# A change to a kernel

A Trainium2 kernel in raw Bass. Each change is traced through the code before it is run; then its result is given, and at the end why.

## The inputs

From the reference program:

~~~python
kernel_name = 'mk_adj_preln_d1_adj_r2_0c1687'
_drawn_inputs = setup_inputs
def setup_inputs(seed: int=0):
    np.random.seed(seed)
    _w = jnp.asarray
    def _rec_inputs():
        import jax
        import jax.numpy as jnp
        _gk = jax.random.key(seed)
        x = 7.22e-05 + 1 * jax.random.normal(jax.random.fold_in(_gk, 1), (8, 1024, 128), jnp.float32)
        _w = (1.0 + jnp.arange(1024, dtype=jnp.float32)) ** (-0.5)
        _w = _w / _w.mean()
        _pij = jnp.clip(0.015625 * _w[:, None] * _w[None, :], 0.0, 1.0)
        _a = jax.random.uniform(jax.random.fold_in(_gk, 2), (8, 1024, 1024)) < _pij
        adj = _a.astype(jnp.int32)
        return (x, adj)
    x, adj = _rec_inputs()
    def _L0_gnn_setup():
        import jax, jax.numpy as jnp
        import numpy as np
        B, N, IN_F, OUT_F = (32, 512, 128, 128)
        ALPHA = 0.2
        NEG_INF = -9000000000000000.0
        key = jax.random.key(seed)
        k1, k2, k3, k4 = jax.random.split(key, 4)
        h = jax.random.normal(k1, (B, N, IN_F), dtype=jnp.float32)
        adj = jax.random.randint(k2, (B, N, N), 0, 2, dtype=jnp.int32)
        W = jax.random.normal(k3, (OUT_F, IN_F), dtype=jnp.float32) * 0.05
        a = jax.random.normal(k4, (1, 2 * OUT_F), dtype=jnp.float32) * 0.05
        return {'h': h, 'adj': adj, 'W': W, 'a': a}
    _L0_gnn_all = _L0_gnn_setup()
    _L0_gnn_in = {k: v for k, v in _L0_gnn_all.items() if k in ('W', 'a')}
    del _L0_gnn_all
    return {'x': x, 'adj': adj, 'L0_gnn_W': _L0_gnn_in['W'], 'L0_gnn_a': _L0_gnn_in['a']}
def setup_inputs(seed=0):
    import zlib
    import numpy as np
    out = dict(_drawn_inputs(seed))
    spreads = {}
    factors = {'L0_gnn_a': 4.715}
    for name, (base, spread) in spreads.items():
        noise = np.random.default_rng([zlib.crc32(name.encode()), seed]).standard_normal(out[name].shape)
        drawn = base * np.exp(spread * noise) if base else spread * noise
        out[name] = jnp.asarray(drawn.astype(out[name].dtype))
    for name, factor in factors.items():
        out[name] = (out[name] * factor).astype(out[name].dtype)
    return out
~~~

## The kernel

This version passes the check below. Parts that the changes do not touch are left out, as marked.

~~~python
import concourse.bass as bass
from concourse import mybir
from contextlib import ExitStack
FP32 = mybir.dt.float32
BF16 = mybir.dt.bfloat16
I32 = mybir.dt.int32
ALU = mybir.AluOpType
ACT = mybir.ActivationFunctionType
AX = mybir.AxisListType
def graph_attention_kernel(nc, x, adj, w, a, out):
    BATCHES, N, D = x.shape
    P = 128
    TILES = N // P
    HT = TILES // 2
    HN = N // 2
    UW = D + 2
    NW = D + 1
    ALPHA = 0.2
    EPS = 1e-5
    CONSTANTS = 7
    LARGE = 2.0 ** 90
# ... lines 22 to 24 left out
    FACTOR = 1.0 - ALPHA
    WH_FILLS = ((0, 3), (3, 6), (6, 8))
    NO_EDGE = -9e15
    FILLS = 4 + len(WH_FILLS)
    x_t = x.rearrange("b (t p) d -> b p t d", p=P)
    out_t = out.rearrange("b (t p) d -> b p t d", p=P)
    adj_t = adj.rearrange("b (t p) j -> b p t j", p=P)
    ctx = ExitStack()
    with ctx:
        def sb(name, shape, dt=FP32):
            return ctx.enter_context(nc.sbuf_tensor(name, shape, dt))
        def sem(name):
            return ctx.enter_context(nc.semaphore(name))
        adj_rows = sb("adj_rows", [P, 4, HT, N], I32)
        weights = sb("weights", [P, 2, TILES, HN])
        xs = sb("xs", [P, BATCHES, TILES * D])
        xn = sb("xn", [P, TILES * D])
        stats = sb("stats", [P, TILES, 6])
        mean_var = sb("mean_var", [P, TILES, 2])
# ... lines 44 to 47 left out
        g_row = sb("g_row", [P, 2, N])
# ... lines 49 to 51 left out
        num = sb("num", [P, 2, HT, NW])
        rden = sb("rden", [P, 2, HT])
        y = sb("y", [P, 2, HT * D])
        ey = sb("ey", [P, 2, HT * D])
        res = sb("res", [P, 2, HT * D])
# ... lines 57 to 64 left out
        var = sb("var", [P, TILES])
        rstd = sb("rstd", [P, TILES])
        neg_half = sb("neg_half", [P, TILES])
        eps = sb("eps", [P, TILES])
        sjmax = sb("sjmax", [P, 1])
        m_all = sb("m_all", [P, 1])
        shift = sb("shift", [P, 2])
        shift_f = sb("shift_f", [P, 2])
        smax = sb("smax", [P, BATCHES])
        smax_all = sb("smax_all", [P, 1])
        unsafe = sb("unsafe", [P, 1], I32)
        adjT = [ctx.enter_context(nc.psum_tensor(f"adjT{i}", [P, 2, HN], BF16)) for i in range(4)]
        nump = [ctx.enter_context(nc.psum_tensor(f"nump{i}", [P, 512], FP32)) for i in range(2)]
        prep = [ctx.enter_context(nc.psum_tensor(f"prep{i}", [P, 512], FP32)) for i in range(2)]
        def dma_sems(name, n):
            return [sem(f"{name}{i}") for i in range(n)]
        zeroed, ident_ready, consts_ready = sem("zeroed"), sem("ident_ready"), sem("consts_ready")
# ... lines 82 to 88 stand in the diff
        prep_filled = sem("prep_filled")
        prep_drained = sem("prep_drained")
        hsum_ready = sem("hsum_ready")
        sjmax_ready, m_ready, shift_ready = sem("sjmax_ready"), sem("m_ready"), sem("shift_ready")
        m_filled = sem("m_filled")
        cols_ready = sem("cols_ready")
        v_ready = sem("v_ready")
        edges_ready = sem("edges_ready")
        adjT_ready = sem("adjT_ready")
        weighted = sem("weighted")
        num_summed = sem("num_summed")
        num_copied = sem("num_copied")
# ... lines 101 to 106 stand in the diff
        gen_e = weights[:, 1, 0:2].rearrange("p a i -> p (a i)")
        gen_mask = weights[:, 1, 2:4].rearrange("p a i -> p (a i)")
        gen_off = weights[:, 1, 4:6].rearrange("p a i -> p (a i)")
        gen_p = weights[:, 1, 6:8].rearrange("p a i -> p (a i)")
        gen_pT = weights[:, 0, 0:2].rearrange("p a i -> p (a i)")
        sj_row = g_row[:, 0]
# ... lines 113 to 117 left out
        gen_stats, gen_mean_var, gen_var = sem("gen_stats"), sem("gen_mean_var"), sem("gen_var")
        gen_rstd, gen_xn = sem("gen_rstd"), sem("gen_xn")
        gen_hT_filled, gen_hT = sem("gen_hT_filled"), sem("gen_hT")
        gen_wh_filled, gen_wh = sem("gen_wh_filled"), sem("gen_wh")
        gen_sj_filled, gen_sj = sem("gen_sj_filled"), sem("gen_sj")
        gen_adj_loaded = sem("gen_adj_loaded")
        gen_chain = sem("gen_chain")
        gen_max_ready, gen_p_ready = sem("gen_max_ready"), sem("gen_p_ready")
        gen_pT_filled, gen_pT_ready = sem("gen_pT_filled"), sem("gen_pT_ready")
# ... lines 127 to 132 left out
        def fixed(n):
            return n, n % 2, n // 2
        def looped(k, c):
            return 2 * k + c, c % 2, k + c // 2
        def wait(eng, semaphore, count):
            if not isinstance(count, int) or count > 0:
                eng.wait_ge(semaphore, count)
# ... lines 140 to 151 left out
        def schedule(eng, first, second, prologue, epilogue=None, after_loop=None):
            prologue()
            first(fixed(0), fixed(1), prep=True, prev=False)
            with eng.Fori(0, LOOPS) as k:
                for c in range(2):
                    second(looped(k, c), looped(k, c + 1), looped(k, c + 2))
                    first(looped(k, c + 1), looped(k, c + 2), prep=True, prev=True)
            if after_loop:
                after_loop()
            second(fixed(BATCHES - 2), fixed(BATCHES - 1), None)
            first(fixed(BATCHES - 1), None, prep=False, prev=True)
            second(fixed(BATCHES - 1), None, None)
            if epilogue:
                epilogue()
        def x_of(n, t0, t1):
            return xs[:, bass.ds(n, 1), t0 * D:t1 * D].rearrange("p o f -> p (o f)")
        def tiles(ap):
            return ap.rearrange("p (t d) -> p t d", d=D)
        def spread(ap, n):
            return ap.unsqueeze(2).to_broadcast([P, n, D])
        def next_of(b):
# ... lines 173 to 181 stand in the diff
            def store(n, half):
                sp.wait_ge(res_ready, 2 * n + half + 1)
# ... lines 184 to 199 stand in the diff
            def second(b, after, ahead):
                if ahead:
                    for half in range(2):
                        sp.wait_ge(edges_ready, 8 * b[0] + 4 * half + 4)
# ... lines 204 to 212 stand in the diff
                             ).then_inc(gen_adj_loaded, 16)
                sp.wait_ge(gen_res_ready, r + 1)
                sp.dma_start(out_t[bass.ds(n, 1), :, t:t + 1, :].rearrange("o p t d -> p (o t d)"), gen_res
                             ).then_inc(small_moves[0], 16)
            def general_end():
                sp.wait_ge(small_moves[0], 16 * (BATCHES + 1 + BATCHES * TILES))
# ... lines 219 to 231 stand in the diff
                                        ALU.mult).then_inc(v_ready, 1)
            def divide(n, half):
                pool.wait_ge(rden_ready, 2 * n + half + 1)
                nc.gpsimd.tensor_tensor(tiles(y[:, half]), num[:, half, :, 0:D], spread(rden[:, half], HT),
                                        ALU.mult).then_inc(y_ready, 1)
            def residual(n, half):
                pool.wait_ge(elu_ready, 2 * n + half + 1)
                pool.wait_ge(small_moves[half], 16 * (n + 1))
                nc.gpsimd.tensor_tensor(res[:, half], ey[:, half], x_of(n, half * HT, (half + 1) * HT),
                                        ALU.add).then_inc(res_ready, 1)
            def prologue():
                nc.gpsimd.memset(ident[:, :], 0.0).then_inc(zeroed, 1)
                nc.gpsimd.memset(ones[:, :], 1.0).then_inc(consts_ready, 1)
                nc.gpsimd.memset(neg_half[:, :], -0.5).then_inc(consts_ready, 1)
                nc.gpsimd.memset(eps[:, :], EPS).then_inc(consts_ready, 1)
                nc.gpsimd.memset(shift_f[:, 0:1], -1.0).then_inc(consts_ready, 1)
                nc.gpsimd.memset(shift_f[:, 1:2], FACTOR).then_inc(consts_ready, 1)
                nc.gpsimd.memset(wh[:, :, UW:UW + 1], 1.0).then_inc(consts_ready, 1)
                nc.gpsimd.memset(tiny_row[:, :, D:D + 1], TINY * N).then_inc(consts_ready, 1)
                pool.wait_ge(zeroed, 1)
                nc.gpsimd.affine_select(out=ident[:, :], in_=ident[:, :], compare_op=ALU.not_equal, fill=1.0,
                                        base=0, pattern=[[-1, P]], channel_multiplier=1).then_inc(ident_ready, 1)
# ... lines 254 to 261 stand in the diff
                    divide(b[0] - 1, 1)
                    residual(b[0] - 1, 1)
                if prep:
                    scale_rows(*next_of(b))
# ... lines 266 to 277 stand in the diff
                pool.wait_ge(gen_var, n + 1)
                nc.gpsimd.tensor_tensor(rstd[:, :], var[:, :], neg_half[:, :], ALU.pow).then_inc(gen_rstd, 1)
# ... lines 280 to 290 stand in the diff
            def drain_wh(n, par):
                for i, (t0, t1) in enumerate(WH_FILLS):
                    f = 2 + i
                    act.wait_ge(prep_filled, FILLS * n + f + 1)
                    src = prep[(par + f) % 2][:, 0:(t1 - t0) * UW].rearrange("p (t c) -> p t c", c=UW)
                    done = nc.scalar.activation(wh[:, t0:t1, 0:UW], src, ACT.Copy)
                    if t1 == TILES:
                        wait(act, num_copied, 4 * (n - 1))
                        o = (t1 - t0) * UW + 2
# ... lines 300 to 320 stand in the diff
                                     scale=LARGE).then_inc(edges_ready, 1)
            def exp_of_negative_part(n, half):
                act.wait_ge(y_ready, 2 * n + half + 1)
                nc.scalar.activation(ey[:, half], y[:, half], ACT.Relu, scale=-1.0).then_inc(neg_ready, 1)
                act.wait_ge(neg_ready, 2 * n + half + 1)
# ... lines 326 to 358 stand in the diff
                    mark_edges(after, 1, 1)
                    mark_edges(after, 1, 2)
# ... lines 361 to 367 stand in the diff
                    act.wait_ge(gen_hT_filled, 2 * n + half + 1)
                    nc.scalar.activation(hT[:, half * HN:(half + 1) * HN], prep[half][:, :], ACT.Relu).then_inc(gen_hT, 1)
                for i, (t0, t1) in enumerate(WH_FILLS):
                    act.wait_ge(gen_wh_filled, len(WH_FILLS) * n + i + 1)
                    src = adjT[i].bitcast(FP32).rearrange("p a i -> p (a i)")[:, 0:(t1 - t0) * UW]
                    nc.scalar.activation(wh[:, t0:t1, 0:UW], src.rearrange("p (t c) -> p t c", c=UW), ACT.Copy
# ... lines 374 to 378 left out
            def general_tile(n, r, t):
# ... lines 380 to 382 left out
                for half in range(2):
                    act.wait_ge(gen_pT_filled, 2 * r + half + 1)
                    nc.scalar.activation(gen_pT[:, half * HN:(half + 1) * HN], prep[half][:, :], ACT.Copy
                                         ).then_inc(gen_pT_ready, 1)
                act.wait_ge(gen_y_ready, r + 1)
                nc.scalar.activation(gen_ey, gen_y, ACT.Relu, scale=-1.0).then_inc(gen_neg, 1)
                act.wait_ge(gen_neg, r + 1)
                nc.scalar.activation(gen_ey, gen_ey, ACT.Exp, scale=-1.0).then_inc(gen_ey_ready, 1)
# ... lines 391 to 416 stand in the diff
                                        apply_absolute_value=True)
                nc.vector.tensor_reduce(sjmax[:, :], wh[:, :, 1], AX.X, ALU.max).then_inc(sjmax_ready, 1)
            def score_shift(n, par):
                dve.wait_ge(m_filled, n + 1)
                nc.vector.tensor_reduce(m_all[:, :], prep[(par + FILLS - 1) % 2][:, 0:P], AX.X, ALU.max
                                        ).then_inc(m_ready, 1)
                dve.wait_ge(m_ready, n + 1)
                wait(dve, prep_drained, FILLS * n)
                nc.vector.tensor_scalar(shift[:, :], shift_f[:, :], m_all[:, 0:1], None, ALU.mult).then_inc(shift_ready, 1)
            def edge_weights(b, half, g):
                n, par, _ = b
                q = 8 * n + 4 * half + g
                if g == 0:
                    dve.wait_ge(prep_drained, FILLS * n + FILLS - 1 + half)
                dve.wait_ge(adjT_ready, q + 1)
                for jj in range(2):
                    jt = 2 * g + jj
                    done = nc.vector.scalar_tensor_tensor(
# ... lines 435 to 441 stand in the diff
                    wait(dve, y_ready, 2 * n + half)
                src = nump[pair][:, 0:2 * NW].rearrange("p (t c) -> p t c", c=NW)
# ... lines 444 to 489 stand in the diff
                    aggregate()
                if after:
                    edge_weights(after, 0, 1)
# ... lines 493 to 506 stand in the diff
                dve.wait_ge(smax_filled, 1)
                nc.vector.tensor_reduce(smax_all[:, :], prep[0][:, 0:P], AX.X, ALU.max).then_inc(smax_known, 1)
                dve.wait_ge(smax_known, 1)
                nc.vector.tensor_scalar(unsafe[:, :], smax_all[:, :], SAFE_SCORE, None, ALU.is_gt).then_inc(unsafe_ready, 1)
            schedule(dve, first, second, prologue, epilogue, choose_path)
# ... lines 512 to 517 stand in the diff
                dve.wait_ge(gen_stats, n + 1)
                nc.vector.memset(gen_scratch[:, :], 0.0)
                for t in range(TILES):
                    last = nc.vector.bn_aggr(mean_var[:, t], stats[:, t])
                last.then_inc(gen_mean_var, 1)
                dve.wait_ge(gen_rstd, n + 1)
                for t in range(TILES):
                    last = nc.vector.tensor_scalar(xn[:, t * D:(t + 1) * D], x_of(n, t, t + 1), mean_var[:, t, 0:1],
                                                   rstd[:, t:t + 1], ALU.subtract, ALU.mult)
                last.then_inc(gen_xn, 1)
            def general_tile(n, r, t):
# ... lines 529 to 531 left out
                nc.vector.tensor_scalar(gen_e, sj_row, wh[:, t, 0:1], None, ALU.add).then_inc(gen_chain, 1)
                chained(1)
                nc.vector.scalar_tensor_tensor(gen_e, gen_e, ALPHA, gen_e, ALU.mult, ALU.max).then_inc(gen_chain, 1)
# ... lines 535 to 547 left out
                nc.vector.tensor_scalar(gen_y, nump[0][:, 0:D], gen_inv[:, 0:1], None, ALU.mult).then_inc(gen_y_ready, 1)
                dve.wait_ge(gen_ey_ready, r + 1)
                nc.vector.scalar_tensor_tensor(gen_ey, gen_ey, -1.0, gen_y, ALU.add, ALU.max).then_inc(gen_elu, 1)
                dve.wait_ge(gen_elu, r + 1)
                dve.wait_ge(small_moves[0], 16 * (BATCHES + 1 + r))
                nc.vector.tensor_tensor(gen_res, gen_ey, x_of(n, t, t + 1), ALU.add).then_inc(gen_res_ready, 1)
            general_path(dve, general_batch, general_tile)
        @block.tensor
        def _(pe):
            def open_fill(n, f):
                wait(pe, prep_drained, FILLS * n + f - 1)
            def fill_hT(n, par, half):
                pe.wait_ge(xn_ready, 2 * n + half + 1)
                open_fill(n, half)
                for t in range(HT):
                    last = nc.tensor.transpose(prep[(par + half) % 2][:, t * P:(t + 1) * P],
                                               xn[:, (half * HT + t) * D:(half * HT + t + 1) * D], ident[:, :])
                last.then_inc(prep_filled, 1)
            def fill_wh(n, par, i):
# ... lines 567 to 573 stand in the diff
                                            start=True, stop=True)
                if t1 == TILES:
                    pe.wait_ge(hsum_ready, n + 1)
                    last = nc.tensor.matmul(bank[:, (t1 - t0) * UW:(t1 - t0 + 1) * UW], hsum_wide[:, :], u[:, :],
                                            start=True, stop=True)
                last.then_inc(prep_filled, 1)
            def fill_m(n, par):
                pe.wait_ge(sjmax_ready, n + 1)
                nc.tensor.transpose(prep[(par + FILLS - 1) % 2][:, 0:P], sjmax[:, 0:1].to_broadcast([P, P]),
                                    ident[:, :]).then_inc(m_filled, 1)
            def fill_si(n, par, half):
# ... lines 585 to 588 left out
                for t in range(HT):
                    last = nc.tensor.transpose(prep[(par + f) % 2][:, t * P:(t + 1) * P],
                                               wh[:, half * HT + t, 0:1].to_broadcast([P, P]), ident[:, :])
                last.then_inc(prep_filled, 1)
            def transpose_group(b, half, g):
                q = 8 * b[0] + 4 * half + g
                pe.wait_ge(edges_ready, q + 1)
                wait(pe, weighted, q - 3)
                for jj in range(2):
                    jt = 2 * g + jj
                    for t in range(HT):
# ... lines 600 to 618 stand in the diff
                pe.wait_ge(ident_ready, 2)
                nc.tensor.transpose(nump[0][:, 0:D], w_rows[:, :], ident[:, :])
# ... lines 621 to 632 stand in the diff
                transpose_group(fixed(0), 0, 2)
                transpose_group(fixed(0), 0, 3)
# ... lines 635 to 665 stand in the diff
                nc.tensor.transpose(prep[0][:, 0:P], smax_all[:, 0:1].to_broadcast([P, P]), ident[:, :]
                                    ).then_inc(smax_filled, 1)
            schedule(pe, first, second, prologue, after_loop=spread_smax)
            def general_batch(n):
                pe.wait_ge(gen_xn, n + 1)
                for half in range(2):
                    for t in range(HT):
                        last = nc.tensor.transpose(prep[half][:, t * P:(t + 1) * P],
                                                   xn[:, (half * HT + t) * D:(half * HT + t + 1) * D], ident[:, :])
                    last.then_inc(gen_hT_filled, 1)
                pe.wait_ge(gen_hT, 2 * n + 2)
                for i, (t0, t1) in enumerate(WH_FILLS):
                    bank = adjT[i].bitcast(FP32).rearrange("p a i -> p (a i)")
                    for t in range(t0, t1):
                        last = nc.tensor.matmul(bank[:, (t - t0) * UW:(t - t0 + 1) * UW], hT[:, t * P:(t + 1) * P],
                                                u[:, :], start=True, stop=True)
                    last.then_inc(gen_wh_filled, 1)
                pe.wait_ge(gen_wh, len(WH_FILLS) * (n + 1))
                for half in range(2):
                    for t in range(HT):
                        last = nc.tensor.transpose(prep[half][:, t * P:(t + 1) * P],
                                                   wh[:, half * HT + t, 1:2].to_broadcast([P, P]), ident[:, :])
                    last.then_inc(gen_sj_filled, 1)
            def general_tile(n, r, t):
                pe.wait_ge(gen_sj, 2 * n + 2)
                pe.wait_ge(gen_p_ready, r + 1)
                for half in range(2):
                    for jj in range(HT):
                        jt = half * HT + jj
                        last = nc.tensor.transpose(prep[half][:, jj * P:(jj + 1) * P], gen_p[:, jt * P:(jt + 1) * P],
# ... lines 696 to 698 left out
                for jt in range(TILES):
                    last = nc.tensor.matmul(nump[0][:, 0:D], gen_pT[:, jt * P:(jt + 1) * P], wh[:, jt, 2:2 + D],
# ... lines 701 to 717 left out
~~~

## The check

Each version is built for the chip and then run in the instruction-level simulator with its race detector on. The run must end, and the outputs must be finite and agree with the reference within bounds. A version can fail by a data race, a semaphore race, a deadlock, NaN or inf, wrong values, a read of memory that it has not written, or a refusal by the build. The simulator fills memory that was never written with NaN and refuses most reads of bytes that still belong to an earlier tile.

## Change 1, to the kernel above

~~~diff
--- before.py
+++ after.py
@@ -82,7 +82,8 @@
         setup_products = sem("setup_products")
         u_ready = sem("u_ready")
         adj_loaded = dma_sems("adj_loaded", 4)
-        x_loaded = dma_sems("x_loaded", 3)
+        adj_head_loaded = sem("adj_head_loaded")
+        x_loaded = dma_sems("x_loaded", 4)
         stats_ready, mean_var_ready = sem("stats_ready"), sem("mean_var_ready")
         var_ready, rstd_ready = sem("var_ready"), sem("rstd_ready")
         xn_ready = sem("xn_ready")
@@ -101,6 +102,8 @@
         rden_ready, y_ready, neg_ready = sem("rden_ready"), sem("y_ready"), sem("neg_ready")
         ey_ready, elu_ready, res_ready = sem("ey_ready"), sem("elu_ready"), sem("res_ready")
         small_moves = dma_sems("small_moves", 2)
+        last_pair_stored = sem("last_pair_stored")
+        warmed = sem("warmed")
         smax_ready, smax_filled, smax_known = sem("smax_ready"), sem("smax_filled"), sem("smax_known")
         unsafe_ready = sem("unsafe_ready")
         gen_adj = adj_rows[:, 0, 0]
@@ -173,9 +176,9 @@
             return b[0] + 1, 1 - b[1]
         @block.sync
         def _(sp):
-            def load_x(n0, n1, s):
-                sp.dma_start(xs[:, n0:n1, :].rearrange("p b (t d) -> p b t d", d=D),
-                             x_t[n0:n1].rearrange("b p t d -> p b t d")).then_inc(x_loaded[s], 16)
+            def load_x(n0, n1, t0, t1, s):
+                sp.dma_start(xs[:, n0:n1, t0 * D:t1 * D].rearrange("p b (t d) -> p b t d", d=D),
+                             x_t[n0:n1, :, t0:t1].rearrange("b p t d -> p b t d")).then_inc(x_loaded[s], 16)
             def load_adj(n, par, half):
                 src = adj_t[bass.ds(n, 1), :, half * HT:(half + 1) * HT, :].rearrange("o p t j -> p (o t) j")
                 sp.dma_start(adj_rows[:, 2 * par + half], src).then_inc(adj_loaded[2 * par + half], 16)
@@ -184,16 +187,19 @@
                 dst = out_t[bass.ds(n, 1), :, half * HT:(half + 1) * HT, :].rearrange("o p t d -> p (o t) d")
                 sp.dma_start(dst, tiles(res[:, half])).then_inc(small_moves[half], 16)
             def prologue():
-                load_x(0, 1, 0)
+                load_x(0, 1, 0, HT, 0)
+                load_x(0, 1, HT, TILES, 1)
                 sp.dma_start(w_rows[:, :], w).then_inc(small_moves[0], 16)
                 with nc.allow_non_contiguous_dma(reason="a is 256 numbers, turned into two columns"):
                     sp.dma_start(a_cols[:, :], a.rearrange("o (c p) -> p (o c)", p=P)).then_inc(small_moves[1], 16)
-                load_adj(0, 0, 0)
-                load_x(1, 2, 1)
+                for cols, semaphore in ((slice(0, HN), adj_head_loaded), (slice(HN, N), adj_loaded[0])):
+                    sp.dma_start(adj_rows[:, 0, :, cols], adj_t[0, :, 0:HT, cols]).then_inc(semaphore, 16)
+                    if cols.start == 0:
+                        load_x(1, 2, 0, TILES, 2)
                 load_adj(0, 0, 1)
                 load_adj(1, 1, 0)
-                load_x(2, BATCHES, 2)
                 load_adj(1, 1, 1)
+                load_x(2, BATCHES, 0, TILES, 3)
             def first(b, after, prep, prev):
                 if prev:
                     store(b[0] - 1, 1)
@@ -204,9 +210,14 @@
                         load_adj(ahead[0], ahead[1], half)
                 store(b[0], 0)
             def epilogue():
-                store(BATCHES - 1, 1)
+                for pair, semaphore in ((0, small_moves[1]), (1, last_pair_stored)):
+                    sp.wait_ge(res_ready, 2 * BATCHES + pair)
+                    t = HT + 2 * pair
+                    sp.dma_start(out_t[BATCHES - 1, :, t:t + 2], tiles(res[:, 1])[:, 2 * pair:2 * pair + 2]
+                                 ).then_inc(semaphore, 16)
                 for half in range(2):
                     sp.wait_ge(small_moves[half], 16 * (BATCHES + 1))
+                sp.wait_ge(last_pair_stored, 16)
             schedule(sp, first, second, prologue, epilogue)
             def general_tile(n, r, t):
                 sp.dma_start(gen_adj, adj_t[bass.ds(n, 1), :, t:t + 1, :].rearrange("o p t j -> p (o t j)")
@@ -219,13 +230,13 @@
             general_path(sp, None, general_tile, general_end)
         @block.gpsimd
         def _(pool):
-            def constants():
-                pool.wait_ge(consts_ready, CONSTANTS)
-            def reciprocal_deviation(n):
-                pool.wait_ge(mean_var_ready, n + 1)
-                nc.gpsimd.tensor_tensor(var[:, :], mean_var[:, :, 1], eps[:, :], ALU.add).then_inc(var_ready, 1)
-                pool.wait_ge(var_ready, n + 1)
-                nc.gpsimd.tensor_tensor(rstd[:, :], var[:, :], neg_half[:, :], ALU.pow).then_inc(rstd_ready, 1)
+            def reciprocal_deviation(count, t0=0, t1=TILES):
+                pool.wait_ge(mean_var_ready, count)
+                nc.gpsimd.tensor_tensor(var[:, t0:t1], mean_var[:, t0:t1, 1], eps[:, t0:t1], ALU.add
+                                        ).then_inc(var_ready, 1)
+                pool.wait_ge(var_ready, count)
+                nc.gpsimd.tensor_tensor(rstd[:, t0:t1], var[:, t0:t1], neg_half[:, t0:t1], ALU.pow
+                                        ).then_inc(rstd_ready, 1)
             def scale_rows(n, par):
                 pool.wait_ge(cols_ready, n + 1)
                 nc.gpsimd.tensor_tensor(v[:, par], wh[:, :, 2:2 + NW], b_col[:, :].unsqueeze(2).to_broadcast([P, TILES, NW]),
@@ -254,8 +265,9 @@
                 pool.wait_ge(ident_ready, 1)
                 nc.gpsimd.tensor_copy(ident_bf[:, :], ident[:, :]).then_inc(ident_ready, 1)
                 pool.wait_ge(consts_ready, CONSTANTS)
-                reciprocal_deviation(0)
-                reciprocal_deviation(1)
+                reciprocal_deviation(1, 0, HT)
+                reciprocal_deviation(2, HT, TILES)
+                reciprocal_deviation(3)
                 scale_rows(0, 0)
             def first(b, after, prep, prev):
                 if prev:
@@ -266,12 +278,9 @@
             def second(b, after, ahead):
                 divide(b[0], 0)
                 if ahead:
-                    reciprocal_deviation(ahead[0])
+                    reciprocal_deviation(ahead[0] + 2)
                 residual(b[0], 0)
-            def epilogue():
-                divide(BATCHES - 1, 1)
-                residual(BATCHES - 1, 1)
-            schedule(pool, first, second, prologue, epilogue)
+            schedule(pool, first, second, prologue)
             def general_batch(n):
                 pool.wait_ge(gen_mean_var, n + 1)
                 nc.gpsimd.tensor_tensor(var[:, :], mean_var[:, :, 1], eps[:, :], ALU.add).then_inc(gen_var, 1)
@@ -280,11 +289,11 @@
             general_path(pool, general_batch, None)
         @block.scalar
         def _(act):
-            def drain_hT(n, par):
-                for half in range(2):
+            def drain_hT(n, par, half):
                     act.wait_ge(prep_filled, FILLS * n + half + 1)
                     nc.scalar.activation(hT[:, half * HN:(half + 1) * HN], prep[(par + half) % 2][:, :], ACT.Relu,
                                          accum_out=hsum[:, half:half + 1]).then_inc(prep_drained, 1)
+            def widen_hsum(n):
                 act.wait_ge(prep_drained, FILLS * n + 2)
                 nc.scalar.activation(hsum_wide[:, :], ones[:, :], ACT.Identity, scale=hsum[:, 0:1],
                                      bias=hsum[:, 1:2]).then_inc(hsum_ready, 1)
@@ -300,21 +309,25 @@
                         done = nc.scalar.activation(tiny_row[:, par, 0:D], prep[(par + f) % 2][:, o:o + D], ACT.Copy,
                                                     scale=TINY)
                     done.then_inc(prep_drained, 1)
-            def exps(n, par):
+            def exp_columns(n, par):
                 act.wait_ge(prep_drained, FILLS * n + FILLS - 2)
                 act.wait_ge(shift_ready, n + 1)
                 nc.scalar.activation(q_col[:, par], wh[:, :, 1], ACT.Exp, bias=shift[:, 1:2], scale=-FACTOR)
                 nc.scalar.activation(b_col[:, :], wh[:, :, 1], ACT.Exp, bias=shift[:, 0:1]).then_inc(cols_ready, 1)
-                for half in range(2):
-                    f = FILLS - 2 + half
-                    act.wait_ge(prep_filled, FILLS * n + f + 1)
-                    nc.scalar.activation(g_row[:, par, half * HN:(half + 1) * HN], prep[(par + f) % 2][:, :],
-                                         ACT.Exp, bias=shift[:, 1:2], scale=FACTOR).then_inc(prep_drained, 1)
+            def exp_rows(n, par, half):
+                f = FILLS - 2 + half
+                act.wait_ge(prep_filled, FILLS * n + f + 1)
+                nc.scalar.activation(g_row[:, par, half * HN:(half + 1) * HN], prep[(par + f) % 2][:, :],
+                                     ACT.Exp, bias=shift[:, 1:2], scale=FACTOR).then_inc(prep_drained, 1)
             def mark_edges(b, half, g):
                 n, par, rnd = b
                 slot = 2 * par + half
+                first_load = isinstance(n, int) and n == 0 and half == 0
+                if first_load and g < 2:
+                    act.wait_ge(adj_head_loaded, 16)
+                elif g == 0 or (first_load and g == 2):
+                    act.wait_ge(adj_loaded[slot], 16 * (rnd + 1))
                 if g == 0:
-                    act.wait_ge(adj_loaded[slot], 16 * (rnd + 1))
                     wait(act, adjT_ready, 8 * n + 4 * half - 4)
                 cols = slice(2 * g * P, 2 * (g + 1) * P)
                 nc.scalar.activation(edges[:, half, :, cols], adj_rows[:, slot, :, cols], ACT.Relu,
@@ -326,33 +339,41 @@
                 nc.scalar.activation(ey[:, half], ey[:, half], ACT.Exp, scale=-1.0).then_inc(ey_ready, 1)
             def prologue():
                 act.wait_ge(consts_ready, CONSTANTS)
-                drain_hT(0, 0)
-                for g in range(2):
-                    mark_edges(fixed(0), 0, g)
+                nc.scalar.activation(rden[:, 0, :], neg_half[:, 0:HT], ACT.Exp).then_inc(warmed, 1)
+                mark_edges(fixed(0), 0, 0)
+                drain_hT(0, 0, 0)
+                mark_edges(fixed(0), 0, 1)
+                drain_hT(0, 0, 1)
+                widen_hsum(0)
                 drain_wh(0, 0)
-                for g in range(2, 4):
-                    mark_edges(fixed(0), 0, g)
-                exps(0, 0)
+                exp_columns(0, 0)
+                exp_rows(0, 0, 0)
+                mark_edges(fixed(0), 0, 2)
+                mark_edges(fixed(0), 0, 3)
+                exp_rows(0, 0, 1)
                 for g in range(4):
                     mark_edges(fixed(0), 1, g)
             def first(b, after, prep, prev):
-                if prep:
-                    drain_hT(*next_of(b))
+                if after:
+                    mark_edges(after, 0, 0)
                 if prev:
                     exp_of_negative_part(b[0] - 1, 1)
-                if after:
-                    mark_edges(after, 0, 0)
+                if prep:
+                    drain_hT(*next_of(b), 0)
+                    drain_hT(*next_of(b), 1)
+                    widen_hsum(next_of(b)[0])
+                if after:
                     mark_edges(after, 0, 1)
                 if prep:
                     drain_wh(*next_of(b))
                 if after:
                     mark_edges(after, 0, 2)
-                if prep:
-                    exps(*next_of(b))
-                if after:
                     mark_edges(after, 0, 3)
             def second(b, after, ahead):
                 if after:
+                    exp_columns(after[0], after[1])
+                    exp_rows(after[0], after[1], 0)
+                    exp_rows(after[0], after[1], 1)
                     mark_edges(after, 1, 0)
                 exp_of_negative_part(b[0], 0)
                 if after:
@@ -361,7 +382,12 @@
                 if after:
                     mark_edges(after, 1, 3)
             def epilogue():
-                exp_of_negative_part(BATCHES - 1, 1)
+                for pair in range(2):
+                    cols = slice(2 * pair * D, 2 * (pair + 1) * D)
+                    act.wait_ge(y_ready, 2 * BATCHES + pair)
+                    nc.scalar.activation(ey[:, 1, cols], y[:, 1, cols], ACT.Relu, scale=-1.0).then_inc(neg_ready, 1)
+                    act.wait_ge(neg_ready, 2 * BATCHES + pair)
+                    nc.scalar.activation(ey[:, 1, cols], ey[:, 1, cols], ACT.Exp, scale=-1.0).then_inc(ey_ready, 1)
             schedule(act, first, second, prologue, epilogue)
             def general_batch(n):
                 for half in range(2):
@@ -391,26 +417,28 @@
             general_path(act, general_batch, general_tile)
         @block.vector
         def _(dve):
-            def row_statistics(n, x_sem):
+            def row_statistics(n, x_sem, t0=0, t1=TILES):
                 dve.wait_ge(x_loaded[x_sem], 16)
-                for t in range(TILES):
+                for t in range(t0, t1):
                     last = nc.vector.bn_stats(stats[:, t], x_of(n, t, t + 1))
                 last.then_inc(stats_ready, 1)
-            def stats_landed(n):
-                dve.wait_ge(stats_ready, n + 1)
-                wait(dve, rstd_ready, n)
-            def aggregate():
-                for t in range(TILES):
+            def stats_landed(count):
+                dve.wait_ge(stats_ready, count)
+                wait(dve, rstd_ready, count - 1)
+            def aggregate(t0=0, t1=TILES):
+                for t in range(t0, t1):
                     last = nc.vector.bn_aggr(mean_var[:, t], stats[:, t])
                 last.then_inc(mean_var_ready, 1)
+            def normalise_tiles(n, t0, t1):
+                for t in range(t0, t1):
+                    done = nc.vector.tensor_scalar(xn[:, t * D:(t + 1) * D], x_of(n, t, t + 1), mean_var[:, t, 0:1],
+                                                   rstd[:, t:t + 1], ALU.subtract, ALU.mult)
+                done.then_inc(xn_ready, 1)
             def normalise(n):
                 wait(dve, prep_filled, FILLS * (n - 1) + 2)
-                dve.wait_ge(rstd_ready, n + 1)
-                for t in range(TILES):
-                    done = nc.vector.tensor_scalar(xn[:, t * D:(t + 1) * D], x_of(n, t, t + 1), mean_var[:, t, 0:1],
-                                                   rstd[:, t:t + 1], ALU.subtract, ALU.mult)
-                    if t % HT == HT - 1:
-                        done.then_inc(xn_ready, 1)
+                dve.wait_ge(rstd_ready, n + 2)
+                normalise_tiles(n, 0, HT)
+                normalise_tiles(n, HT, TILES)
             def score_maxima(n, par):
                 dve.wait_ge(prep_drained, FILLS * n + FILLS - 2)
                 nc.vector.tensor_reduce(smax[:, bass.ds(n, 1)], wh[:, :, 0:2], AX.XY, ALU.max,
@@ -435,7 +463,7 @@
                         weights[:, half, jt], g_row[:, par, half * HN:(half + 1) * HN], q_col[:, par, jt:jt + 1],
                         adjT[g][:, jj], ALU.max, ALU.min)
                 done.then_inc(weighted, 1)
-            def copy_pair(b, half, pair):
+            def copy_pair(b, half, pair, last=False):
                 n, par, _ = b
                 dve.wait_ge(num_summed, 4 * n + 2 * half + pair + 1)
                 if pair == 0:
@@ -444,46 +472,53 @@
                 nc.vector.tensor_tensor(num[:, half, 2 * pair:2 * pair + 2], src,
                                         tiny_row[:, par:par + 1, :].to_broadcast([P, 2, NW]),
                                         ALU.add).then_inc(num_copied, 1)
-                if pair == 1:
-                    dve.wait_ge(num_copied, 4 * n + 2 * half + 2)
-                    nc.vector.reciprocal(rden[:, half], num[:, half, :, D]).then_inc(rden_ready, 1)
+                if pair == 1 or last:
+                    t0 = 2 * pair if last else 0
+                    dve.wait_ge(num_copied, 4 * n + 2 * half + pair + 1)
+                    nc.vector.reciprocal(rden[:, half, t0:2 * pair + 2], num[:, half, t0:2 * pair + 2, D]
+                                         ).then_inc(rden_ready, 1)
             def elu(n, half):
                 dve.wait_ge(ey_ready, 2 * n + half + 1)
                 nc.vector.scalar_tensor_tensor(ey[:, half], ey[:, half], -1.0, y[:, half],
                                                ALU.add, ALU.max).then_inc(elu_ready, 1)
             def prologue():
-                row_statistics(0, 0)
-                stats_landed(0)
-                aggregate()
+                for half in range(2):
+                    row_statistics(0, half, half * HT, (half + 1) * HT)
+                    dve.wait_ge(stats_ready, half + 1)
+                    aggregate(half * HT, (half + 1) * HT)
                 dve.wait_ge(setup_products, 1)
                 nc.vector.tensor_copy(u[:, 2:UW], nump[0][:, 0:D]).then_inc(u_ready, 1)
                 nc.vector.tensor_copy(u[:, 0:2], nump[1][:, 0:2]).then_inc(u_ready, 1)
-                normalise(0)
-                row_statistics(1, 1)
-                stats_landed(1)
+                for half in range(2):
+                    dve.wait_ge(rstd_ready, half + 1)
+                    normalise_tiles(0, half * HT, (half + 1) * HT)
+                row_statistics(1, 2)
+                stats_landed(3)
                 aggregate()
+                normalise(1)
                 score_maxima(0, 0)
                 score_shift(0, 0)
-                normalise(1)
                 for g in range(4):
                     edge_weights(fixed(0), 0, g)
             def first(b, after, prep, prev):
+                if prep and prev:
+                    normalise(b[0] + 1)
                 edge_weights(b, 1, 0)
                 edge_weights(b, 1, 1)
                 if prev:
                     elu(b[0] - 1, 1)
+                edge_weights(b, 1, 2)
                 if prep:
                     score_maxima(*next_of(b))
-                edge_weights(b, 1, 2)
                 copy_pair(b, 0, 0)
+                copy_pair(b, 0, 1)
                 if prep:
                     score_shift(*next_of(b))
                 edge_weights(b, 1, 3)
-                copy_pair(b, 0, 1)
             def second(b, after, ahead):
                 if ahead:
-                    row_statistics(ahead[0], 2)
-                    stats_landed(ahead[0])
+                    row_statistics(ahead[0], 3)
+                    stats_landed(ahead[0] + 2)
                 if after:
                     edge_weights(after, 0, 0)
                 if ahead:
@@ -493,14 +528,28 @@
                 elu(b[0], 0)
                 if after:
                     edge_weights(after, 0, 2)
-                if ahead:
-                    normalise(ahead[0])
-                copy_pair(b, 1, 0)
-                if after:
+                    copy_pair(b, 1, 0)
+                    copy_pair(b, 1, 1)
                     edge_weights(after, 0, 3)
-                copy_pair(b, 1, 1)
             def epilogue():
-                elu(BATCHES - 1, 1)
+                for pair in range(2):
+                    count = 2 * BATCHES + pair
+                    cols = slice(2 * pair * D, 2 * (pair + 1) * D)
+                    copy_pair(fixed(BATCHES - 1), 1, pair, last=True)
+                    dve.wait_ge(rden_ready, count)
+                    nc.vector.tensor_tensor(tiles(y[:, 1])[:, 2 * pair:2 * pair + 2], num[:, 1, 2 * pair:2 * pair + 2, 0:D],
+                                            spread(rden[:, 1, 2 * pair:2 * pair + 2], 2), ALU.mult).then_inc(y_ready, 1)
+                for pair in range(2):
+                    count = 2 * BATCHES + pair
+                    cols = slice(2 * pair * D, 2 * (pair + 1) * D)
+                    dve.wait_ge(ey_ready, count)
+                    nc.vector.scalar_tensor_tensor(ey[:, 1, cols], ey[:, 1, cols], -1.0, y[:, 1, cols],
+                                                   ALU.add, ALU.max).then_inc(elu_ready, 1)
+                    dve.wait_ge(elu_ready, count)
+                    dve.wait_ge(small_moves[1], 16 * BATCHES)
+                    nc.vector.tensor_tensor(res[:, 1, cols], ey[:, 1, cols],
+                                            x_of(BATCHES - 1, HT + 2 * pair, HT + 2 * pair + 2), ALU.add
+                                            ).then_inc(res_ready, 1)
             def choose_path():
                 dve.wait_ge(sjmax_ready, BATCHES)
                 nc.vector.tensor_reduce(smax_all[:, :], smax[:, :], AX.X, ALU.max).then_inc(smax_ready, 1)
@@ -512,6 +561,7 @@
             def general_batch(n):
                 for half in range(2):
                     dve.wait_ge(small_moves[half], 16 * (BATCHES + 1))
+                dve.wait_ge(last_pair_stored, 16)
                 for t in range(TILES):
                     last = nc.vector.bn_stats(stats[:, t], x_of(n, t, t + 1))
                 last.then_inc(gen_stats, 1)
@@ -567,7 +617,7 @@
                 f = 2 + i
                 t0, t1 = WH_FILLS[i]
                 open_fill(n, f)
-                pe.wait_ge(prep_drained, FILLS * n + 2)
+                pe.wait_ge(prep_drained, FILLS * n + (1 if t1 <= HT else 2))
                 bank = prep[(par + f) % 2]
                 for t in range(t0, t1):
                     last = nc.tensor.matmul(bank[:, (t - t0) * UW:(t - t0 + 1) * UW], hT[:, t * P:(t + 1) * P], u[:, :],
@@ -600,19 +650,40 @@
                         last = nc.tensor.transpose(adjT[g][:, jj, t * P:(t + 1) * P],
                                                    edges[:, half, t, jt * P:(jt + 1) * P], ident_bf[:, :])
                 last.then_inc(adjT_ready, 1)
-            def sum_tile(b, half, g):
+            def sum_quarter(b, half, quarter):
                 n, par, _ = b
-                if g == 0:
-                    pe.wait_ge(weighted, 8 * n + 4 * half + 4)
-                    pe.wait_ge(v_ready, n + 1)
-                if g % 2 == 0:
-                    wait(pe, num_copied, 4 * n + 2 * half + g // 2 - 1)
-                dst = nump[g // 2][:, (g % 2) * NW:(g % 2 + 1) * NW]
-                for jt in range(TILES):
-                    last = nc.tensor.matmul(dst, weights[:, half, jt, g * P:(g + 1) * P], v[:, par, jt],
-                                            start=jt == 0, stop=jt == TILES - 1)
-                if g % 2:
-                    last.then_inc(num_summed, 1)
+                odd = quarter // 2
+                def add(i, jts):
+                    for jt in jts:
+                        last = nc.tensor.matmul(nump[i // 2][:, (i % 2) * NW:(i % 2 + 1) * NW],
+                                                weights[:, half, jt, i * P:(i + 1) * P], v[:, par, jt],
+                                                start=jt == 0, stop=jt == TILES - 1)
+                    return last
+                j0 = HT * (quarter % 2)
+                if odd:
+                    for i in (1, 3):
+                        last = add(i, range(j0, j0 + HT))
+                        if quarter == 3:
+                            last.then_inc(num_summed, 1)
+                    return
+                for g in (j0 // 2, j0 // 2 + 1):
+                    pe.wait_ge(weighted, 8 * n + 4 * half + g + 1)
+                    if g == 0:
+                        pe.wait_ge(v_ready, n + 1)
+                    for i in (0, 2):
+                        if g == 0:
+                            wait(pe, num_copied, 4 * n + 2 * half + i // 2 - 1)
+                        add(i, (2 * g, 2 * g + 1))
+            def sum_last_pair(b, pair):
+                n, par, _ = b
+                pe.wait_ge(weighted, 8 * n + 8)
+                wait(pe, num_copied, 4 * n + 2 + pair - 1)
+                for i in (2 * pair, 2 * pair + 1):
+                    dst = nump[pair][:, (i % 2) * NW:(i % 2 + 1) * NW]
+                    for jt in range(TILES):
+                        last = nc.tensor.matmul(dst, weights[:, 1, jt, i * P:(i + 1) * P], v[:, par, jt],
+                                                start=jt == 0, stop=jt == TILES - 1)
+                last.then_inc(num_summed, 1)
             def prologue():
                 pe.wait_ge(small_moves[0], 16)
                 pe.wait_ge(small_moves[1], 16)
@@ -621,12 +692,13 @@
                 nc.tensor.matmul(nump[1][:, 0:2], w_rows[:, :], a_cols[:, :], start=True, stop=True
                                  ).then_inc(setup_products, 1)
                 fill_hT(0, 0, 0)
+                transpose_group(fixed(0), 0, 0)
                 fill_hT(0, 0, 1)
                 pe.wait_ge(u_ready, 2)
-                for i in range(len(WH_FILLS)):
-                    fill_wh(0, 0, i)
-                transpose_group(fixed(0), 0, 0)
+                fill_wh(0, 0, 0)
                 transpose_group(fixed(0), 0, 1)
+                fill_wh(0, 0, 1)
+                fill_wh(0, 0, 2)
                 fill_m(0, 0)
                 fill_si(0, 0, 0)
                 fill_si(0, 0, 1)
@@ -635,31 +707,33 @@
             def first(b, after, prep, prev):
                 m = next_of(b)
                 transpose_group(b, 1, 0)
+                sum_quarter(b, 0, 0)
+                transpose_group(b, 1, 1)
                 if prep:
                     fill_hT(*m, 0)
                     fill_hT(*m, 1)
-                sum_tile(b, 0, 0)
-                transpose_group(b, 1, 1)
+                sum_quarter(b, 0, 1)
+                transpose_group(b, 1, 2)
                 if prep:
                     fill_wh(*m, 0)
                     fill_wh(*m, 1)
-                sum_tile(b, 0, 1)
-                transpose_group(b, 1, 2)
+                sum_quarter(b, 0, 2)
+                transpose_group(b, 1, 3)
                 if prep:
                     fill_wh(*m, 2)
-                sum_tile(b, 0, 2)
-                transpose_group(b, 1, 3)
+                sum_quarter(b, 0, 3)
                 if prep:
                     fill_m(*m)
                     fill_si(*m, 0)
-                sum_tile(b, 0, 3)
-                if prep:
                     fill_si(*m, 1)
             def second(b, after, ahead):
-                for g in range(4):
-                    if after:
+                if after:
+                    for g in range(4):
                         transpose_group(after, 0, g)
-                    sum_tile(b, 1, g)
+                        sum_quarter(b, 1, g)
+                else:
+                    for pair in range(2):
+                        sum_last_pair(b, pair)
             def spread_smax():
                 pe.wait_ge(smax_ready, 1)
                 pe.wait_ge(prep_drained, FILLS * BATCHES)
~~~

### Trace

1. Hunks in order.
- `x_loaded` grows to 4; `adj_head_loaded`, `last_pair_stored` and `warmed` are new.
- SP: x(0) is loaded in two halves, the first adj block in two column halves; the last store is split into two pairs.
- Pool: `reciprocal_deviation(count, t0, t1)`; batch n now has count n+2; the epilogue (divide and residual of batch 7 half 1) is removed.
- ACT: `drain_hT` per half, `widen_hsum`, `exps` split and moved to `second`, a warm Exp into `rden[:, 0]`, an epilogue in pairs.
- DVE: statistics in halves, `normalise` moved to `first`, `copy_pair` moved and given `last`, an epilogue that does y, elu and res itself.
- PE: `fill_wh` waits for fewer drains, `sum_quarter` replaces `sum_tile`, `sum_last_pair` is new, and the interleaving is new.

2. Loads. `adj_rows[:, 0, :, 0:512]` increments `adj_head_loaded`, and columns 512:1024 increment `adj_loaded[0]` to 16. `mark_edges(fixed(0), 0, g)` reads columns 256g to 256g+256. Groups 0 and 1 wait for the head, and group 2 waits for `adj_loaded[0]` 16. Batch 2 in the same slot has rnd 1 and waits for 32, which its own load supplies. This closes.

3. Statistics counts. Batch 0 gives `mean_var_ready` 1 and 2, batch 1 gives 3, batch n gives n+2. Pool waits for 1, 2, 3 and then `ahead[0] + 2`; `normalise(n)` waits for `rstd_ready` n+2. Can `rstd` be overwritten while normalise(0) reads it? `reciprocal_deviation(3)` waits for the third aggregate, which DVE issues after both `normalise_tiles(0, ...)` calls and after `stats_landed(3)`. In the loop, normalise(b+1) opens first(b), ahead of the aggregate for b+2. It closes.

4. Warm Exp. It reads `neg_half` after `consts_ready` 7 and writes `rden[:, 0, :]`. The first DVE reciprocal there follows `num_summed`, then `weighted`, then `adjT_ready`, then `edges_ready`, all downstream of later ACT work. The `warmed` semaphore has no waiter. It closes.

5. Prologue on PE and ACT. PE runs fill_hT 0, group 0 (`edges_ready` 1), fill_hT 1, fill_wh 0, group 1. ACT marks group 0 before drain_hT 0 and group 1 before drain_hT 1, so each wait has its producer earlier. `fill_wh(0, 0, 0)` covers tiles 0 to 2, all in the first half of hT, so `prep_drained` 1 suffices; bank prep[0] was drained by that same count. fill_wh 1 covers tiles 3 to 5 and waits for 2.

6. Accumulation flags. `sum_quarter` opens several groups; can one `start` destroy another? By the Trainium skill's page on PSUM, a first matmul clears the written bits of the whole bank on the 32-partition quadrants that it writes. Quarters 0 and 1 run i = 0 (nump[0]) and i = 2 (nump[1]) through jt 0 to 7. Quarters 2 and 3 run i = 1 and 3, and only quarter 2 starts them. No two open groups share a bank. `num_summed` rises at i = 1 and i = 3 in quarter 3, when both columns of the pair are finished.

7. Loop cycle check, middle batch b = 3. ACT's second(3) runs exps for batch 4; it needs `shift_ready` 5 from DVE first(3) and `prep_filled` 34 and 35 from PE first(3). DVE's shift for batch 4 waits for `prep_drained` 28, which ACT second(2) gives. PE's fill_hT(4) needs `prep_drained` 27 and 28, given by the same. `copy_pair(3, 0, 0)` waits for `num_summed` 13, from PE's quarter 3 after `fill_wh(*m, 2)`, whose needs are all earlier ACT work. Pool's `scale_rows(4)` waits for `cols_ready` 5, given at the start of ACT second(3), which does not need Pool second(3). No cycle appears.

8. Reuse in the loop. weights half 0 for batch b+1 are written in DVE second(b), after `copy_pair(b, 0, 1)` in first(b) saw `num_summed` 4b+2. `v` of b+1 is written after Pool's `divide(b-1, 1)`, downstream of all sums of b-1. `wh` is rewritten only after PE's fill_wh, which follows the `v_ready` wait in quarter 0. `spread_smax` waits for `prep_drained` 56, given by ACT second(6), which needs nothing from PE's second(6). These close.

9. Epilogue, `rden_ready` and `y_ready`. Pool's last divide is (7, 0), count 15. `copy_pair(7, 1, 0, last=True)` keeps `wait(dve, y_ready, 2 * n + half)`, which is 15, so Pool's 15 increments precede DVE's 16th and 17th. ACT waits for 16 and 17. `num_summed` 31 and 32, `num_copied` 31 and 32, `rden_ready` 16 and 17 agree. The handover of `y_ready` from Pool to DVE is ordered.

10. Epilogue, `elu_ready`. All increments come from DVE. Pool's residual(7, 0) waits for 15, and later counts only arrive after the real one. It closes.

11. Epilogue, `res_ready`. Increments: Pool gives 14 for batches 0 to 6, and residual(7, 0) gives the 15th. DVE now gives two more through `.then_inc(res_ready, 1)`. Does DVE wait for Pool's 15th? Its waits on the way are `ey_ready` 15, `num_summed` 31 and 32, `y_ready` 15, `num_copied`, `rden_ready`, `ey_ready` 16 and 17, `elu_ready` 16 and 17, and `small_moves[1]` 128.
- `y_ready` 15 comes from divide(7, 0), which Pool issues before residual(7, 0).
- `small_moves[1]` 128 is the a_cols load plus seven stores, the last being store(6, 1). SP issues that in first(7), before store(7, 0), on `res_ready` 14.
- `ey_ready` 16 and 17 come from ACT, which waits for `y_ready` 16 and 17, increments made by DVE itself.
None of these is downstream of residual(7, 0).

12. Consequence. SP's `store(7, 0)` does `sp.wait_ge(res_ready, 15)` and reads `res[:, 0]`. With Pool still in residual(7, 0), the count is 14; DVE's pair 0 can raise it to 15, and SP would send `res[:, 0]` unfinished. Likewise the wait for 16 in SP's epilogue can be met by Pool's increment plus one of DVE's, or by both of DVE's. Before the change all 16 increments came from Pool in its own order, so each count had one meaning. Could timing hide this? Pool's residual probably ends first, because DVE still has copies, reciprocals and a trip through ACT to do. That is likelihood, not order: the Trainium skill's overview states that engines run in parallel and synchronise only through semaphores.

13. Remaining places. DVE's write to `res[:, 1, cols]` is guarded by `small_moves[1]` 128. `ey[:, 1]` is rewritten by ACT after `y_ready` 16, downstream of divide(7, 0), which follows residual(6, 1) in Pool's queue. The final waits of 144 on `small_moves[1]` (a_cols, seven stores, pair 0) and 16 on `last_pair_stored` add up.

14. Weighing. Counts, banks and reuse elsewhere close, and no deadlock was found. The one fault is `res_ready`, incremented by Pool and DVE with no order between Pool's 15th increment and DVE's two, while SP waits for 15. The possible early read of `res[:, 0]` follows from that wait being ambiguous. The forecast is that the race detector reports a semaphore race on `res_ready` around the last batch, even if the values come out right.

Verdict before the run: it fails with a semaphore race (chance of passing: 17 in 100).

### Result

The version failed with a semaphore race.

~~~text
SemaphoreRace: DVE (I-1465) increments semaphore 138:res_ready from 15 to 16 and is not ordered after SP (I-155)'s wait for it >= 15, which can be met by Pool (I-428) (incremented it to 15) and also by this update: on hardware the wait may pass after either.
~~~

## Trying a fix

Steps 11 and 12 found this fault: Pool's residual(7, 0) raises `res_ready` to 15, SP's `store(7, 0)` waits for that, and DVE's pair 0 raises 15 to 16 unordered. DVE must wait for 15 before either `res` write; the other handover, `y_ready`, already waits.

~~~diff
--- before.py
+++ after.py
@@ -548,4 +548,5 @@
                     dve.wait_ge(elu_ready, count)
                     dve.wait_ge(small_moves[1], 16 * BATCHES)
+                    dve.wait_ge(res_ready, 2 * BATCHES - 1)
                     nc.vector.tensor_tensor(res[:, 1, cols], ey[:, 1, cols],
                                             x_of(BATCHES - 1, HT + 2 * pair, HT + 2 * pair + 2), ALU.add
~~~

DVE's increments to 16 and 17 now follow all 15 of Pool's, which are the ones that SP's wait counted, so each count has one meaning. No cycle arises: residual(7, 0) needs `elu_ready` 15 from DVE's second(7) and `small_moves[0]` 128 from store(6, 0), both independent of DVE's epilogue. The totals stay the same. A fault in the new general path or a left-out line could still show, but the other counts close. Chance of passing: 88 in 100.

The patched version passed the check.

The run confirms that DVE's wait for 15 removes the race and that no second fault shows in the simulator; the patched version was not run on a chip. The patch cures the fault. It gives up overlap between DVE's `res` writes and Pool's residual(7, 0); in the second pass of the loop the wait is already met. The forecast's "new general path" is wrong: that path is old, and its printed hunk only adds `dve.wait_ge(last_pair_stored, 16)`.

## Why change 1 failed

The rule is settled from the check's source: for a `>=` wait, an increment that the wait did not count is safe when it is ordered after the wait, or after the increments that the wait counted. Before the change all 16 increments of `res_ready` came from Pool in sequence, which gave the second kind of order.

The output on a chip could be wrong: engines synchronise only through semaphores, so SP could send `res[:, 0]` before Pool finishes it. No run here shows how often.

The trace in hindsight. Steps 11 and 12 decided the case and hold. Step 9 holds too: the wait for `y_ready` 15 orders that handover from Pool to DVE.

Step 12's remark that Pool's residual "probably ends first" was a guess about timing, rightly not used to close the doubt.

The trace named no second fault. The failing run settles little beyond its message. The patched version's pass supports steps 2 to 10 and 13, whose code the patch leaves unchanged apart from the added wait, in the simulator only.

To carry over. When part of the work that increments a counting semaphore moves to another engine, list for each waited count every increment that could reach it, and check that each increment that the wait did not count, from either engine, is ordered after that wait or after the increments that the wait counted; here DVE's wait on the earlier `y_ready` did not order it after Pool's later `res_ready`.
